# A change to a kernel

A Trainium2 kernel in raw Bass. Each change is traced through the code before it is run; then its result is given, and at the end why.

## The inputs

From the reference program:

~~~python
kernel_name = 'mk_conv_preact_d4_conv_nhwc128_r2_9071e2'
~~~

The reference program's inputs, by name, type and shape:

~~~text
x: float32 [16, 48, 48, 64]
L0_conv_Wf: float32 [64, 132]
L0_conv_bf: float32 [132]
L0_conv_k0: float32 [3, 3, 1, 64]
L0_conv_k1: float32 [5, 5, 1, 64]
L0_conv_k2: float32 [7, 7, 1, 64]
L0_conv_Wh: float32 [64, 64]
L0_conv_bh: float32 [64]
L0_conv_gamma: float32 [64]
L0_conv_beta: float32 [64]
L0_conv_Wp: float32 [64, 64]
L0_conv_bp: float32 [64]
L1_conv_ln_w: float32 [64]
L1_conv_ln_b: float32 [64]
L1_conv_w1: float32 [512, 64]
L1_conv_w2: float32 [64, 256]
L2_conv_A_kernel: float32 [64, 7, 7]
L2_conv_B_kernel: float32 [64, 7, 7]
L2_conv_gate_A_kernel: float32 [64, 7, 7]
L2_conv_gate_B_kernel: float32 [64, 7, 7]
L2_conv_W_out: float32 [64, 64]
L2_conv_b_out: float32 [64]
L3_conv_kernel: float32 [3, 3, 64, 64]
L3_conv_bias: float32 [64]
L3_conv_offset_w: float32 [3, 3, 64, 18]
L3_conv_offset_b: float32 [18]
~~~

## The kernel

This version passes the check below. Parts that the changes do not touch are left out, as marked.

~~~python
import concourse.bass as bass
from concourse import mybir
from collections import namedtuple
from contextlib import ExitStack
FP32 = mybir.dt.float32
BF16 = mybir.dt.bfloat16
I32 = mybir.dt.int32
U32 = mybir.dt.uint32
ALU = mybir.AluOpType
ACT = mybir.ActivationFunctionType
AX = mybir.AxisListType
B, H, W, C = 16, 48, 48, 64
HW = H * W
PITCH = W + 4
PP = PITCH + W
NR = H // 2
# ... lines 17 to 20 left out
ORG = 50
# ... lines 22 to 25 left out
TL0 = sum(ND0) * PITCH
ZL0 = ORG + (sum(ND0) + 1) * PITCH + 50
ND2 = 10
TL2 = 3 * ND2 * PITCH
ZL2 = ORG + (3 * ND2 + 1) * PITCH + 50
TAB = (H + 1) * (W + 1)
class Link:
    def __init__(self, eng, sem, per):
        self.eng, self.sem, self.per, self.base, self.n = eng, sem, per, 0, 0
    def image(self, index):
        assert self.n in (0, self.per), (self.n, self.per)
        self.base, self.n = index * self.per, 0
# ... lines 38 to 41 left out
def halves(ap):
    return ap[0:W], ap[PITCH:PP]
# ... lines 44 to 52 left out
class Tensors:
    def __init__(self, nc, ctx, ins, out):
        def sb(name, shape, dt=FP32):
            return ctx.enter_context(nc.sbuf_tensor(name, shape, dt))
# ... lines 57 to 64 left out
        self.ident = sb("ident", [128, 128])
# ... lines 66 to 87 left out
def apv(t, offset, dims):
    return bass.AP(t.tensor, t.offset + offset, dims)
def phase_prep(nc, T):
    I = T.ins
    with ExitStack() as ctx:
        def sb(name, shape, dt=FP32):
            return ctx.enter_context(nc.sbuf_tensor(name, shape, dt))
        S = sems(nc, ctx, "p_load p_taps p_const p_dve p_pe p_zero p_pad p_toep")
# ... lines 96 to 120 left out
        zpad = sb("zpad", [128, (W + 1) * 2 * C])
        ps = ctx.enter_context(nc.psum_tensor("ps", [128, 512], FP32))
        psb = ctx.enter_context(nc.psum_tensor("psb", [128, 8, 128], BF16))
        psc = ctx.enter_context(nc.psum_tensor("psc", [128, 8, 128], BF16))
# ... lines 125 to 151 left out
        def _(sp):
            for dst, src in taps:
                with nc.allow_non_contiguous_dma(reason="few weights"):
                    sp.dma_start(dst, src).then_inc(S.p_taps, 16)
            sp.wait_ge(S.p_const, 1)
            for dst, src in loads:
                with nc.allow_non_contiguous_dma(reason="few weights"):
                    sp.dma_start(dst, src).then_inc(S.p_load, 16)
            sp.wait_ge(S.p_const, 1)
            for i in range(7):
                h = (i - 3) % H
                slot, par = ((h - (H - 4)) // 2) % (H // 2), h % 2
                for j in range(7):
                    p = par * PITCH + W - 1 - (j - 3) % W
# ... lines 166 to 171 left out
            zv = zpad[0:1, :].rearrange("p (x k c) -> p x k c", x=W + 1, k=2)
            for table in T.table:
                t6 = table.rearrange("(b y x) (k c) -> b y x k c", b=1, y=H + 1, x=W + 1, k=4)
                with nc.allow_non_contiguous_dma(reason="borders"):
                    sp.dma_start(t6[:, 0, :, 0:2, :], zv).then_inc(S.p_pad, 16)
                    sp.dma_start(t6[:, H, :, 2:4, :], zv).then_inc(S.p_pad, 16)
                    for k in range(4):
                        y, x = (1 if k < 2 else 0), (0 if k % 2 == 0 else W)
# ... lines 180 to 185 left out
        def _(pool):
# ... lines 187 to 196 left out
            nc.gpsimd.memset(T.ident[:, :], 0.0).then_inc(S.p_const, 1)
            pool.wait_ge(S.p_const, 2)
            nc.gpsimd.affine_select(out=T.ident[:, :], in_=T.ident[:, :], compare_op=ALU.not_equal, fill=1.0,
                                    base=0, pattern=[[-1, 128]], channel_multiplier=1).then_inc(S.p_const, 1)
            nc.gpsimd.affine_select(out=T.mirror[:, :], in_=T.mirror[:, :], compare_op=ALU.not_equal, fill=1.0,
                                    base=1 - W, pattern=[[1, PP]], channel_multiplier=1).then_inc(S.p_const, 1)
            pool.wait_ge(S.p_const, 4)
            nc.gpsimd.affine_select(out=T.mirror[:, :], in_=T.mirror[:, :], compare_op=ALU.not_equal, fill=1.0,
                                    base=-(2 * PITCH + W - 1), pattern=[[1, PP]], channel_multiplier=1)
            nc.gpsimd.affine_select(out=T.onesp[:, :], in_=T.onesp[:, :], compare_op=ALU.is_ge, fill=0.0,
                                    base=W - 1, pattern=[[0, PP]], channel_multiplier=-1)
            nc.gpsimd.affine_select(out=side[:, :], in_=side[:, :], compare_op=ALU.is_ge, fill=0.0,
                                    base=-PITCH, pattern=[[0, PP]], channel_multiplier=1).then_inc(S.p_const, 1)
# ... lines 210 to 212 left out
        def _(dve):
# ... lines 214 to 224 left out
            for l, k in enumerate(KS0):
# ... lines 226 to 228 left out
                dst = apv(z0[:, :], ORG + r0 * PITCH - flip * pad, [[p0, C], [-PITCH, k], [flip, k]])
                v.tensor_copy(dst, kt[l][:, :, :])
            for s in range(3):
                tap = k2[:, s, :].rearrange("p (i j) -> p i j", j=7)
                r0 = s * ND2 + 5 - 3
                for ver, (j0, n, sh) in enumerate(((0, 0, 0), (0, 3, W), (4, 3, -W))):
                    dst = apv(z2[:, :, :], ver * ZL2 + ORG + r0 * PITCH + 3, [[p2, C], [PITCH, 7], [-1, 7]])
                    v.tensor_copy(dst, tap)
                    if n:
                        dst = apv(z2[:, :, :], ver * ZL2 + ORG + r0 * PITCH + 3 - j0 - sh, [[p2, C], [PITCH, 7], [-1, n]])
                        v.tensor_copy(dst, tap[:, :, j0:j0 + n])
# ... lines 240 to 243 left out
            link(v.tensor_copy(T.identb[:, :], T.ident[:, :]))
# ... lines 245 to 279 left out
            for t in range(2):
# ... lines 281 to 283 left out
                for k in range(3):
                    link(v.tensor_copy(T.w2q[:, k, t, :], psc[:, 2 * k + t, 0:C]))
        @block.tensor
        def _(pe):
# ... lines 288 to 291 left out
            for t in range(2):
# ... lines 293 to 295 left out
                for k in range(3):
                    last = nc.tensor.transpose(psc[:, 2 * k + t, 0:C], parts2[:, k, 128 * t:128 * t + 128], T.identb[0:C, 0:C])
            last.then_inc(S.p_pe, 1)
class GroupNorm:
    def __init__(self, nc, ctx, T, np_, tiles, tag, sq=None):
        def sb(name, shape):
            return ctx.enter_context(nc.sbuf_tensor(tag + name, shape, FP32))
        self.nc, self.T, self.np_, self.tiles = nc, T, np_, tiles
# ... lines 304 to 311 left out
        self.squared, self.reduced, self.summed, self.var, self.rstd = \
            [ctx.enter_context(nc.semaphore(tag + n)) for n in ("squared", "reduced", "summed", "var", "rstd")]
    def act_square(self, act, xs, n):
        act.wait_ge(self.reduced, n + 1)
        self.nc.scalar.activation(self.sq, xs, ACT.Square).then_inc(self.squared, 1)
    def pe_sum(self, pe, n):
        pe.wait_ge(self.reduced, n + 2)
        self.nc.tensor.matmul(self.ps[:, :], (self.T.onesp if self.np_ == PP else self.T.onesg)[:, :], self.red[:, :],
                              start=True, stop=True).then_inc(self.summed, 1)
    def pool_rstd(self, pool, n):
        pool.wait_ge(self.var, n + 1)
        self.nc.gpsimd.tensor_tensor(self.rs[:, :], self.m2[:, :], self.T.mhalf[0:self.np_, :], ALU.pow).then_inc(self.rstd, 1)
    def dve_stats(self, dve, link, xs, n):
        self.dve_sums(dve, xs, n)
        self.dve_var(dve, link, n)
        self.dve_scale(dve, link, n)
    def dve_sums(self, dve, xs, n):
        v = self.nc.vector
        v.tensor_reduce(self.red[:, 0:C], xs.rearrange("p j c -> p c j"), AX.X, ALU.add)
        dve.wait_ge(self.squared, n + 1)
        v.tensor_reduce(self.red[:, C:2 * C], self.sq.rearrange("p j c -> p c j"), AX.X, ALU.add).then_inc(self.reduced, 1)
    def dve_var(self, dve, link, n):
        v = self.nc.vector
        dve.wait_ge(self.summed, n + 1)
        link(v.tensor_reduce(self.ms[:, :], self.ps[:, :].rearrange("p (g t) -> p g t", t=2), AX.X, ALU.add))
        mean, sqm = self.ms[:, 0:NG], self.ms[:, NG:C]
        link(v.tensor_tensor(self.m2[:, :], mean, mean, ALU.mult))
        link(v.scalar_tensor_tensor(self.m2[:, :], self.m2[:, :], -1.0, sqm, ALU.mult, ALU.add))
        v.tensor_scalar(self.m2[:, :], self.m2[:, :], 0.0, 1e-5, ALU.max, ALU.add).then_inc(self.var, 1)
    def dve_scale(self, dve, link, n):
        v = self.nc.vector
        mean = self.ms[:, 0:NG]
        dve.wait_ge(self.rstd, n + 1)
        g2 = [self.np_, NG, 2]
        v.tensor_copy(self.a[:, :].rearrange("p (g t) -> p g t", t=2), bc(self.rs[:, :], g2, 2))
        link(v.scalar_tensor_tensor(self.d[:, :].rearrange("p (g t) -> p g t", t=2), bc(mean, g2, 2), -1.0,
                                    bc(self.rs[:, :], g2, 2), ALU.mult, ALU.mult))
    def rows(self, ap):
        return bc(ap[:, :], [self.np_, self.tiles, C], 1)
def pair_dma(nc, eng, tile, dram, n, sem, load):
    for h, part in enumerate(halves(tile)):
        side = dram[bass.ds(n, 1), h, :, :, :].rearrange("a w r c -> (a w) r c")
        with nc.allow_non_contiguous_dma(reason="256-byte rows"):
            eng.dma_start(part, side).then_inc(sem, 16) if load else eng.dma_start(side, part).then_inc(sem, 16)
def phase_a(nc, T):
    xd = T.ins["x"].rearrange("b (r h) w c -> b h w r c", h=2)
    qd = T.q.rearrange("b (r h w) c -> b h w r c", h=2, w=W)
    with ExitStack() as ctx:
        def sb(name, shape, dt=FP32):
            return ctx.enter_context(nc.sbuf_tensor("a_" + name, shape, dt))
        QG, CG = 8, 6
        S = sems(nc, ctx, "a_x_in0 a_x_in1 a_x_used a_ones a_xn a_dve a_xt_full a_xt_free a_q_full a_c_full a_q_free a_c_free a_q_ready a_q_out0 a_q_out1")
# ... lines 364 to 370 stand in the diff
        pst = [ctx.enter_context(nc.psum_tensor(f"a_pst{k}", [C + 1, 4, PP], FP32)) for k in range(2)]
        psq = [ctx.enter_context(nc.psum_tensor(f"a_psq{k}", [PP, QG, C], FP32)) for k in range(3)]
        psc = [ctx.enter_context(nc.psum_tensor(f"a_psc{k}", [PP, CG, C + 4], FP32)) for k in range(2)]
# ... lines 374 to 393 stand in the diff
                sp.wait_ge(q_out[u], 32 * B // 2)
        @block.gpsimd
# ... lines 396 to 402 stand in the diff
        def _(act):
# ... lines 404 to 414 stand in the diff
                        for h in (0, PITCH):
                            dst = apv(xm[:, :, :], 4 * g * PP + h + W - 1, [list(xm[:, :, :].ap[0]), [PP, 4], [-1, W]])
                            last = nc.scalar.activation(dst, pst[g % 2][:, :, h:h + W], ACT.Copy)
                        last.then_inc(S.a_xt_free, 1)
                    for g in range(NR // QG):
                        act.wait_ge(S.a_q_full, n * (NR // QG) + g + 1)
# ... lines 421 to 426 stand in the diff
            dve.sem_inc(gn.reduced, 1)
# ... lines 428 to 457 stand in the diff
                    for k in range(QG):
                        last = nc.tensor.matmul(psq[g][:, k, :], xt[:, QG * g + k, :], T.wf[:, 0:C], start=True, stop=True)
                    last.then_inc(S.a_q_full, 1)
                for g in range(NR // CG):
                    pe.wait_ge(S.a_c_free, n * (NR // CG) + g + 1)
                    for k in range(CG):
# ... lines 464 to 469 stand in the diff
    return last
def toeplitz(t, d):
    return t[:, d * PITCH:d * PITCH + PP]
def phase_b(nc, T):
    HALO = 2
    WB = NR + 2 * HALO
    NS = 4
    with ExitStack() as ctx:
        def sb(name, shape, dt=FP32):
            return ctx.enter_context(nc.sbuf_tensor("b_" + name, shape, dt))
        S = sems(nc, ctx, "b_zero b_in0 b_c0 b_c1 b_c2 b_g0 b_g1 b_g2 b_acc b_dve b_t_free b_mean b_ctx b_mir "
                          "b_t_in0 b_t_in1 b_t_in2 b_t_in3")
        t_in = (S.b_t_in0, S.b_t_in1, S.b_t_in2, S.b_t_in3)
        tt = [sb(f"t{k}", [PP, TL0]) for k in range(NS)]
        b0 = [sb(f"x0_{k}", [PP, B, WB]) for k in range(2)]
        b1 = [sb(f"x1_{k}", [PP, B, WB]) for k in range(NS)]
        b2 = [sb(f"x2_{k}", [PP, B, WB]) for k in range(NS)]
        b3 = [sb(f"x3_{k}", [PP, B, NR]) for k in range(2)]
        tmp = sb("tmp", [PP, B, NR])
        csum = sb("csum", [PP, C, B])
        ps = [[ctx.enter_context(nc.psum_tensor(f"b_ps{l}{k}", [PP, B, NR], FP32)) for k in range(2)] for l in range(3)]
        psm = ctx.enter_context(nc.psum_tensor("b_psm", [PP, B, NR], FP32))
        psg = ctx.enter_context(nc.psum_tensor("b_psg", [C, B], FP32))
        block = ctx.enter_context(nc.Block())
        mid = slice(HALO, HALO + NR)
        def steps(eng, body):
            for c in range(NS):
                body(c, c, (True, c >= 1, c >= 2))
            with eng.Fori(1, C // NS) as i:
                for k in range(NS):
                    body(NS * i + k, k, (True, True, True))
            for c in (C, C + 1):
                body(c, c % NS, (False, c == C, True))
        @block.sync
        def _(sp):
            def load(c, k):
                sp.wait_ge(S.b_t_free, c + 1)
                for hi in range(2):
                    src = bass.AP(T.zl0.tensor, T.zl0.offset + ORG + PITCH * (1 - hi) - (W - 1) + c * ZL0, [[1, W], [1, TL0]])
                    sp.dma_start(halves(tt[k])[hi][:, :], src).then_inc(t_in[k], 16)
            sp.wait_ge(S.b_zero, 2 + 3 * NS)
            with sp.Fori(0, C // NS) as i:
                for k in range(NS):
                    load(NS * i + k, k)
        @block.gpsimd
        def _(pool):
# ... lines 516 to 519 left out
            with pool.Fori(0, C // 2) as i:
                for k in range(2):
                    c = 2 * i + k
                    pool.wait_ge(S.b_c0, c + 1)
                    src = T.R[:, bass.ds(c, 1), :].rearrange("p a (b r) -> p (a b) r", b=B)
                    nc.gpsimd.tensor_copy(b0[k][:, :, mid], src).then_inc(S.b_in0, 1)
        @block.tensor
        def _(pe):
# ... lines 528 to 556 left out
            with pe.Fori(1, C // NS) as i:
# ... lines 558 to 567 left out
        def _(act):
            act.wait_ge(S.b_zero, 2 + 3 * NS)
            def body(c, k, on):
                for l in range(3):
# ... lines 572 to 576 left out
                    dst = ((b1[kk], b2[kk])[l][:, :, mid] if l < 2 else b3[kk % 2][:, :, :])
                    nc.scalar.activation(dst, ps[l][kk % 2][:, :, :], ACT.Gelu).then_inc((S.b_g0, S.b_g1, S.b_g2)[l], 1)
# ... lines 579 to 582 left out
        def _(dve):
            link = Link(dve, S.b_dve, 4)
            dve.sem_inc(S.b_acc, NS)
            def one(c, k):
                link.image(c)
                rc = T.R[:, bass.ds(c, 1), :].rearrange("p a (b r) -> p (a b) r", b=B)
                gate = [T.R[:, C + l, :].rearrange("p (b r) -> p b r", b=B) for l in range(3)]
                dve.wait_ge(S.b_g2, c + 1)
                nc.vector.tensor_reduce(csum[:, bass.ds(c, 1), :].rearrange("p a b -> p (a b)"), b3[k % 2][:, :, :], AX.X, ALU.add).then_inc(S.b_mean, 1)
# ... lines 592 to 597 left out
            with dve.Fori(0, C // NS) as i:
                for k in range(NS):
                    one(NS * i + k, k)
def phase_c(nc, T):
    lay = "b (r h w) c -> b h w r c"
    xd = T.ins["x"].rearrange("b (r h) w c -> b h w r c", h=2)
    qd = T.q.rearrange(lay, h=2, w=W)
    od = T.x1.rearrange(lay, h=2, w=W)
    with ExitStack() as ctx:
        def sb(name, shape, dt=FP32):
            return ctx.enter_context(nc.sbuf_tensor("c_" + name, shape, dt))
        S = sems(nc, ctx, "c_in0 c_in1 c_ones c_cs c_cs_used c_t_full c_t_free c_gw c_gwc c_gwr c_m_full c_m_free c_xo c_sq "
                          "c_var c_rstd c_dve c_aug c_u_full c_u_free c_o_full c_o_free c_x1 c_out0 c_out1")
        cin, cout = (S.c_in0, S.c_in1), (S.c_out0, S.c_out1)
        xs = sb("xs", [PP, 2, NR, C])
        qs = sb("qs", [PP, 2, NR, C])
# ... lines 614 to 616 left out
        xt = sb("xt", [C + 1, NR, PP])
# ... lines 618 to 622 left out
        pst = [ctx.enter_context(nc.psum_tensor(f"c_pst{k}", [C + 2, 4, PP], FP32)) for k in range(2)]
        psm = [ctx.enter_context(nc.psum_tensor(f"c_psm{k}", [PP, 8, C], FP32)) for k in range(3)]
        psw = ctx.enter_context(nc.psum_tensor("c_psw", [PP, C], FP32))
# ... lines 626 to 628 left out
        def _(sp):
            def load(n, u, first):
                if not first:
                    sp.wait_ge(cout[u], 32 * half[0])
                for dst, src in ((xs, xd), (qs, qd)):
                    pair_dma(nc, sp, dst[:, u, :, :], src, n, cin[u], True)
            def store(n, u):
                sp.wait_ge(S.c_x1, n + 1)
                pair_dma(nc, sp, xs[:, u, :, :], od, n, cout[u], False)
            half = [None]
            sp.wait_ge(S.c_ones, 1)
            load(0, 0, True)
            load(1, 1, True)
            with sp.Fori(1, B // 2) as i:
                half[0] = i
                store(2 * i - 2, 0)
                load(2 * i, 0, False)
                store(2 * i - 1, 1)
                load(2 * i + 1, 1, False)
            store(B - 2, 0)
            store(B - 1, 1)
# ... lines 650 to 652 left out
        def _(pool):
            nc.gpsimd.memset(xs[:, :, :, :], 0.0)
            nc.gpsimd.memset(gw[:, :], 0.0)
            nc.gpsimd.memset(qs[:, :, :, :], 0.0).then_inc(S.c_ones, 1)
            nc.gpsimd.memset(cs[:, :, 1:2], 1.0).then_inc(S.c_ones, 1)
            with pool.Fori(0, B) as n:
                pool.wait_ge(S.c_cs_used, n + 1)
                src = T.R[:, :, bass.ds(n * NR, NR)].rearrange("p c r -> p r c")
# ... lines 661 to 665 left out
        def _(pe):
            pe.sem_inc(S.c_cs_used, 1)
            pe.wait_ge(S.c_ones, 2)
            with pe.Fori(0, B // 2) as i:
                for u in range(2):
# ... lines 671 to 674 left out
                    for g in range(GT):
                        pe.wait_ge(S.c_t_free, 2 * n * GT + g + 1)
                        for k in range(4):
                            last = nc.tensor.transpose(pst[g % 2][:, k, :], cs[:, 4 * g + k, :], T.ident[0:PP, 0:PP])
# ... lines 679 to 689 left out
                    for g in range(GT):
                        pe.wait_ge(S.c_t_free, (2 * n + 1) * GT + g + 1)
                        for k in range(4):
                            last = nc.tensor.transpose(pst[g % 2][0:C + 1, k, :], xo[:, 4 * g + k, :], T.ident[0:PP, 0:PP])
                        last.then_inc(S.c_t_full, 1)
                    for g in range(GM):
                        pe.wait_ge(S.c_t_free, (2 * n + 1) * GT + 2 * g + 4)
                        pe.wait_ge(S.c_m_free, (2 * n + 1) * GM + g + 1)
                        for k in range(8):
                            last = nc.tensor.matmul(psm[g][:, k, :], xt[:, 8 * g + k, :], T.wp[:, :], start=True, stop=True)
                        last.then_inc(S.c_m_full, 1)
        @block.scalar
        def _(act):
            act.sem_inc(S.c_t_free, 2)
            act.wait_ge(S.c_ones, 1)
            with act.Fori(0, B // 2) as i:
                for u in range(2):
                    n = 2 * i + u
                    nc.scalar.activation(gw[0:C, 0:1], T.gt[:, bass.ds(n, 1)], ACT.Copy).then_inc(S.c_gwc, 1)
                    act.wait_ge(S.c_gw, n + 1)
                    nc.scalar.activation(T.wh[0:1, u, :], psw[0:1, :], ACT.Copy).then_inc(S.c_gwr, 1)
                    for g in range(GT):
                        act.wait_ge(S.c_t_full, 2 * n * GT + g + 1)
                        nc.scalar.activation(ct[:, 4 * g:4 * g + 4, :], pst[g % 2][:, :, :], ACT.Copy).then_inc(S.c_t_free, 1)
                    act.wait_ge(S.c_xo, n + 1)
                    nc.scalar.activation(sq[:, :, :], xo[:, :, 0:C], ACT.Square).then_inc(S.c_sq, 1)
                    for g in range(GT):
                        act.wait_ge(S.c_t_full, (2 * n + 1) * GT + g + 1)
                        nc.scalar.activation(xt[:, 4 * g:4 * g + 4, :], pst[g % 2][0:C + 1, :, :], ACT.Copy).then_inc(S.c_t_free, 1)
        @block.vector
        def _(dve):
# ... lines 721 to 723 left out
            with dve.Fori(0, B // 2) as i:
                for u in range(2):
                    n = 2 * i + u
                    link.image(n)
                    dve.wait_ge(cin[u], 64 * (i + 1))
                    for g in range(GM):
                        dve.wait_ge(S.c_m_full, 2 * n * GM + g + 1)
                        last = v.tensor_tensor(xo[:, 8 * g:8 * g + 8, 0:C], qs[:, u, 8 * g:8 * g + 8, :], psm[g][:, :, :], ALU.mult)
# ... lines 732 to 743 left out
                    for g in range(GM):
# ... lines 745 to 747 left out
                        last = v.tensor_tensor(xs[:, u, 8 * g:8 * g + 8, :], xs[:, u, 8 * g:8 * g + 8, :], t, ALU.add)
# ... lines 749 to 752 left out
def phase_l1(nc, T):
    sd, od = (t.rearrange("b (j p) c -> b p j c", p=128) for t in (T.x1, T.x2))
    with ExitStack() as ctx:
        def sb(name, shape, dt=FP32):
            return ctx.enter_context(nc.sbuf_tensor("l_" + name, shape, dt))
        S = sems(nc, ctx, "l_in0 l_in1 l_dve l_xn l_sqh l_var l_rstd l_hq l_ht_full l_tr_free l_tr_full l_ab_full l_relu l_g "
                          "l_gq l_o_full l_o_free l_x2 l_out0 l_out1 l_v l_e l_vv")
        lin, lout = (S.l_in0, S.l_in1), (S.l_out0, S.l_out1)
        gn = GroupNorm(nc, ctx, T, 128, J, "l_gn_")
        F = 4 * C
        xs = sb("xs", [128, 2, J, C])
        xn = sb("xn", [128, J, C])
# ... lines 765 to 785 left out
        def _(sp):
            def load(n, u):
                with nc.allow_non_contiguous_dma(reason="256-byte rows"):
                    sp.dma_start(xs[:, u, :, :], sd[bass.ds(n, 1), :, :, :].rearrange("a p j c -> (a p) j c")).then_inc(lin[u], 16)
            def store(n, u):
                sp.wait_ge(S.l_x2, n + 1)
                with nc.allow_non_contiguous_dma(reason="256-byte rows"):
                    sp.dma_start(od[bass.ds(n, 1), :, :, :].rearrange("a p j c -> (a p) j c"), xs[:, u, :, :]).then_inc(lout[u], 16)
            load(0, 0)
            load(1, 1)
            with sp.Fori(1, B // 2) as i:
                for u in range(2):
                    store(2 * i - 2 + u, u)
                    sp.wait_ge(lout[u], 16 * i)
                    load(2 * i + u, u)
            store(B - 2, 0)
            store(B - 1, 1)
# ... lines 803 to 805 left out
        def _(pool):
            with pool.Fori(0, B) as n:
                gn.pool_rstd(pool, n)
# ... lines 809 to 811 left out
        def _(pe):
            with pe.Fori(0, B // 2) as i:
                for u in range(2):
                    n = 2 * i + u
                    gn.pe_sum(pe, n)
# ... lines 817 to 845 left out
        def _(act):
            act.sem_inc(S.l_tr_free, 2)
            with act.Fori(0, B // 2) as i:
                for u in range(2):
                    n = 2 * i + u
                    act.wait_ge(lin[u], 16 * (i + 1))
                    gn.act_square(act, xs[:, u, :, :], n)
                    act.wait_ge(S.l_xn, n + 1)
                    nc.scalar.activation(ex[:, :, :], xn[:, :, :], ACT.Square).then_inc(S.l_sqh, 1)
                    for k in range(J // 6):
                        act.wait_ge(S.l_tr_full, n * NT + k + 1)
                        nc.scalar.activation(ht[:, 6 * k:6 * k + 6, :], ptr[(u * NT + k) % 2][:, :, :], ACT.Copy).then_inc(S.l_tr_free, 1)
# ... lines 858 to 861 left out
                    for k in range(J // 3):
                        act.wait_ge(S.l_tr_full, n * NT + J // 6 + k + 1)
                        nc.scalar.activation(gt[:, 3 * k:3 * k + 3, :, :].rearrange("p j a t -> p (j a) t"), ptr[(u * NT + J // 6 + k) % 2][:, :, :], ACT.Copy).then_inc(S.l_tr_free, 1)
        @block.vector
        def _(dve):
            v = nc.vector
            link = Link(dve, S.l_dve, 35)
            dve.sem_inc(gn.reduced, 1)
# ... lines 870 to 877 left out
            with dve.Fori(0, B // 2) as i:
                for u in range(2):
                    n = 2 * i + u
                    link.image(n)
                    dve.wait_ge(lin[u], 16 * (i + 1))
                    gn.dve_stats(dve, link, xs[:, u, :, :], n)
                    shape = [128, J, C]
                    link(v.tensor_tensor(xn[:, :, :], xs[:, u, :, :], gn.rows(gn.a), ALU.mult))
                    v.tensor_tensor(xn[:, :, :], xn[:, :, :], gn.rows(gn.d), ALU.add).then_inc(S.l_xn, 1)
                    dve.wait_ge(S.l_xn, n + 1)
                    v.tensor_reduce(s1[:, :], xn[:, :, :], AX.X, ALU.add)
# ... lines 889 to 894 left out
                    link(v.tensor_tensor(xn[:, :, :], xn[:, :, :], bc(s1[:, :], shape, 2), ALU.subtract))
                    dve.wait_ge(S.l_rstd, n + 1)
                    link(v.tensor_tensor(xn[:, :, :], xn[:, :, :], bc(rs[:, :], shape, 2), ALU.mult))
                    link(v.tensor_tensor(xn[:, :, :], xn[:, :, :], bc(T.lnw[:, :], shape, 1), ALU.mult))
                    link(v.tensor_tensor(xn[:, :, :], xn[:, :, :], bc(T.lnb[:, :], shape, 1), ALU.add))
                    link(v.tensor_reduce(am[:, :], xn[:, :, :], AX.X, ALU.max, apply_absolute_value=True))
# ... lines 901 to 903 left out
                    link(v.tensor_tensor(xn[:, :, :], xn[:, :, :], bc(fs[:, :], shape, 2), ALU.mult))
                    quantise(xn[:, :, :], ex[:, :, :], hq[:, :, 0, :])
# ... lines 906 to 918 left out
                    for k in range(J // 6):
# ... lines 920 to 922 left out
                        v.tensor_tensor(xs[:, u, 6 * k:6 * k + 6, :], xs[:, u, 6 * k:6 * k + 6, :], t, ALU.add).then_inc(S.l_o_free, 1)
# ... lines 924 to 926 left out
def phase_d0(nc, T):
    sd = T.x2.rearrange("b (r h w) c -> b h w r c", h=2, w=W)
    with ExitStack() as ctx:
        def sb(name, shape, dt=FP32):
            return ctx.enter_context(nc.sbuf_tensor("n_" + name, shape, dt))
        S = sems(nc, ctx, "n_in0 n_in1 n_used n_zero n_dve n_scaled n_done")
        x_in = (S.n_in0, S.n_in1)
        gn = GroupNorm(nc, ctx, T, PP, NR, "n_gn_")
        xs = sb("xs", [PP, 2, NR, C])
# ... lines 936 to 938 left out
        def _(sp):
            sp.wait_ge(S.n_zero, 1)
            with sp.Fori(0, B // 2) as i:
                for u in range(2):
                    sp.wait_ge(S.n_used, 2 * i + u + 1)
                    pair_dma(nc, sp, xs[:, u, :, :], sd, 2 * i + u, x_in[u], True)
        @block.gpsimd
        def _(pool):
            nc.gpsimd.memset(xs[:, :, :, :], 0.0).then_inc(S.n_zero, 1)
            with pool.Fori(0, B) as n:
                gn.pool_rstd(pool, n)
        @block.scalar
        def _(act):
            with act.Fori(0, B // 2) as i:
                for u in range(2):
                    act.wait_ge(x_in[u], 32 * (i + 1))
                    gn.act_square(act, xs[:, u, :, :], 2 * i + u)
        @block.vector
        def _(dve):
            link = Link(dve, S.n_dve, 4)
            dve.sem_inc(gn.reduced, 1)
            dve.sem_inc(S.n_used, 2)
            with dve.Fori(0, B // 2) as i:
                for u in range(2):
                    n = 2 * i + u
                    link.image(n)
                    dve.wait_ge(x_in[u], 32 * (i + 1))
                    gn.dve_stats(dve, link, xs[:, u, :, :], n)
                    nc.vector.tensor_tensor(xa[:, u, :, :], xs[:, u, :, :], gn.rows(gn.a), ALU.mult).then_inc(S.n_used, 1)
                    dve.wait_ge(S.n_used, n + 3)
                    dst = T.R[:, 0:C, bass.ds(n * NR, NR)].rearrange("p c r -> p r c")
                    nc.vector.tensor_tensor(dst, xa[:, u, :, :], gn.rows(gn.d), ALU.add).then_inc(S.n_done, 1)
        @block.tensor
        def _(pe):
            with pe.Fori(0, B) as n:
                gn.pe_sum(pe, n)
def phase_d(nc, T):
# ... lines 976 to 978 left out
    with ExitStack() as ctx:
        def sb(name, shape, dt=FP32):
            return ctx.enter_context(nc.sbuf_tensor("d_" + name, shape, dt))
        S = sems(nc, ctx, "d_zero d_t_in0 d_t_in1 d_t_used d_st d_conv d_ps_free d_e d_bt d_sp d_dve d_at d_ea d_h d_abs d_exp d_exp2")
        t_in = (S.d_t_in0, S.d_t_in1)
        tt = [sb(f"t{k}", [PP, 3, ND2 * PITCH]) for k in range(2)]
# ... lines 985 to 998 left out
        def _(sp):
            sp.wait_ge(S.d_zero, 2)
            with sp.Fori(0, C // 2) as i:
                for k in range(2):
                    c = 2 * i + k
                    sp.wait_ge(S.d_t_used, c + 1)
                    for hi in range(2):
                        for ver, w0, nw in ((0, 3, W - 6), (1, 0, 3), (2, W - 3, 3)):
                            src = bass.AP(T.zl2.tensor, T.zl2.offset + c * (3 * ZL2) + ver * ZL2 + ORG + PITCH * (1 - hi) - (W - 1) + w0,
                                          [[1, nw], [1, TL2]])
                            dst = halves(tt[k])[hi][w0:w0 + nw, :, :].rearrange("p s t -> p (s t)")
                            sp.dma_start(dst, src).then_inc(t_in[k], 16)
        @block.gpsimd
        def _(pool):
            for k in range(2):
                nc.gpsimd.memset(tt[k][:, :, :], 0.0).then_inc(S.d_zero, 1)
            with pool.Fori(0, C // 2) as i:
                for k in range(2):
                    c = 2 * i + k
                    pool.wait_ge(S.d_t_used, c + 1)
                    src = T.R[:, bass.ds(c, 1), :].rearrange("p a (b r) -> p (a b) r", b=B)
# ... lines 1020 to 1023 left out
        def _(pe):
            pe.sem_inc(S.d_t_used, 2)
            with pe.Fori(0, C // 2) as i:
# ... lines 1027 to 1040 left out
        def _(act):
            with act.Fori(0, C // 2) as i:
# ... lines 1043 to 1058 left out
        def _(dve):
# ... lines 1060 to 1063 left out
            with dve.Fori(0, C // 2) as i:
                for k in range(2):
                    c = 2 * i + k
                    link.image(c)
# ... lines 1068 to 1070 left out
                    ap = T.apatch[:, bass.ds(c, 1), :].to_broadcast([PP, B, AR])
# ... lines 1072 to 1090 left out
                    rc = T.R[:, bass.ds(c, 1), :].rearrange("p a (b r) -> p (a b) r", b=B)
# ... lines 1092 to 1096 left out
def phase_e(nc, T):
    x2d = T.x2.rearrange("b (r h w) c -> b h w r c", h=2, w=W)
    x3d = T.x3.rearrange("b (r h w) c -> b h w r c", h=2, w=W)
# ... lines 1100 to 1102 left out
    KK, PAD = 9, W
    NI = J * KK * 2
    NBUF = 2
    with ExitStack() as ctx:
        def sb(name, shape, dt=FP32):
            return ctx.enter_context(nc.sbuf_tensor("e_" + name, shape, dt))
        S = sems(nc, ctx, "e_x2_in e_x3_out e_xr_in e_table e_out e_zero e_dve e_hs e_hs_used e_t_full e_t_free e_m_full e_x3 e_xn "
                          "e_idx e_idx_used e_w e_iota e_sv e_m_free "
                          "e_add e_sum e_g0a e_g0b e_g1a e_g1b e_vw e_v_full e_v_free e_o_full e_o_free e_ot e_xdup e_grid e_sp_go e_pool_go")
        gin = ((S.e_g0a, S.e_g0b), (S.e_g1a, S.e_g1b))
        PARTS = ((0, 4), (4, KK))
        xs = T.R[:, C:C + 4, :].rearrange("p a n -> p (a n)").rearrange("p (r c) -> p r c", c=C)
        hs = sb("hs", [PP, NR, C + 1])
        xn = sb("xn", [PP, NR, 2, C])
        gn = GroupNorm(nc, ctx, T, PP, NR, "e_gn_", sq=xn[:, :, 1, :])
# ... lines 1118 to 1137 left out
        psv = [ctx.enter_context(nc.psum_tensor(f"e_psv{k}", [128, 4, 128], FP32)) for k in range(2)]
        psw = ctx.enter_context(nc.psum_tensor("e_psw", [128, 2, 128], FP32))
# ... lines 1140 to 1144 left out
        def _(sp):
            def first(n, nu):
                pair_dma(nc, sp, xs[:, :, :], x2d, n, S.e_x2_in, True)
                sp.wait_ge(S.e_x3, n + 1)
                sp.sem_inc(S.e_sp_go, 1)
                pair_dma(nc, sp, xs[:, :, :], x3d, n, S.e_x3_out, False)
                sp.wait_ge(S.e_xn, n + 1)
                sp.sem_inc(S.e_sp_go, 1)
                for dy in range(2):
                    for dx in range(2):
                        for h, part in enumerate(halves(xn)):
                            y0 = h - dy + 1
                            dst = tab[nu][1 - dx:1 - dx + W, y0:y0 + 2 * NR - 1:2, (2 * dy + dx) * C:(2 * dy + dx + 1) * C]
                            with nc.allow_non_contiguous_dma(reason="256-byte rows"):
                                sp.dma_start(dst, part[:, :, 0, :]).then_inc(S.e_table, 16)
# ... lines 1160 to 1164 left out
            def second(n):
                sp.wait_ge(S.e_ot, n + 1)
                sp.sem_inc(S.e_sp_go, 1)
                with nc.allow_non_contiguous_dma(reason="256-byte rows"):
                    sp.dma_start(outd[bass.ds(n, 1), :, :, :].rearrange("a p j c -> (a p) j c"), xr[:, :, :]).then_inc(S.e_out, 16)
            def residual(n):
                with nc.allow_non_contiguous_dma(reason="256-byte rows"):
                    sp.dma_start(xr[:, :, :], x3t[bass.ds(n, 1), :, :, :].rearrange("a p j c -> (a p) j c")).then_inc(S.e_xr_in, 16)
            sp.sem_inc(S.e_sv, 1)
            sp.wait_ge(S.e_zero, 1)
            def image(n, nu):
                first(n + 1, 1 - nu)
                second(n)
                sp.wait_ge(S.e_out, 16 * (n + 1))
                sp.sem_inc(S.e_sp_go, 1)
                residual(n + 1)
            first(0, 0)
            residual(0)
            with sp.Fori(0, B // 2 - 1) as i:
                for u in range(2):
                    image(2 * i + u, u)
            image(B - 2, 0)
# ... lines 1187 to 1189 left out
        def _(pool):
            nc.gpsimd.memset(xs[:, :, :], 0.0)
# ... lines 1192 to 1200 left out
            def image(n, nu, ahead):
                pool.wait_ge(S.e_idx, n + 1)
                pool.wait_ge(S.e_sv, n + 2)
                pool.sem_inc(S.e_pool_go, 1)
                for j in range(J):
                    k = j % NBUF
                    for part, (q0, q1) in enumerate(PARTS):
                        pool.wait_ge(S.e_vw, 2 * (n * J + j) + 1 + part)
                        pool.sem_inc(S.e_pool_go, 1)
                        for q in range(q0, q1):
                            off = bass.IndirectOffsetOnAxis(ap=idx[:, nu, j * KK + q:j * KK + q + 1], axis=0)
                            nc.gpsimd.indirect_dma_start(gb[k][:, 4 * q:4 * q + 4, :].rearrange("p a c -> p (a c)"), None, T.table[nu], off)\
                                .then_inc(gin[k][part], 16)
                    if ahead and j == 5:
                        gn.pool_rstd(pool, n + 1)
            gn.pool_rstd(pool, 0)
            with pool.Fori(0, B // 2 - 1) as i:
                for u in range(2):
                    image(2 * i + u, u, True)
            image(B - 2, 0, True)
            image(B - 1, 1, False)
        @block.tensor
        def _(pe):
# ... lines 1224 to 1226 left out
            def piece(n, j):
# ... lines 1228 to 1230 left out
                if j < 2:
                    if j == 0:
                        pe.wait_ge(S.e_hs, n + 1)
                    for g in range(GT // 2 * j, GT // 2 * (j + 1)):
                        p = bank(g)
                        for k in range(4):
                            last = nc.tensor.transpose(p[0:C + 1, k * PP:(k + 1) * PP], hs[:, 4 * g + k, :], T.ident[0:PP, 0:PP])
                        last.then_inc(S.e_t_full, 1)
                if j == 2:
# ... lines 1240 to 1247 left out
                    gn.pe_sum(pe, n)
                if j == 7:
                    pe.wait_ge(S.e_xdup, n + 1)
                    for g in range(GT):
                        p = bank(GT + GM + g)
                        for k in range(4):
                            last = nc.tensor.transpose(p[:, k * PP:(k + 1) * PP], xn[:, 4 * g + k, :, :].rearrange("p a c -> p (a c)"), T.ident[0:PP, 0:PP])
                        last.then_inc(S.e_t_full, 1)
                if 8 <= j < 16:
# ... lines 1257 to 1259 left out
                    for t in range(J * (j - 8) // 8, J * (j - 7) // 8):
                        o = psx[(XG - 1) % 2][:, 18 * t:18 * t + 18]
                        for dy in range(3):
                            t0 = PAD + 128 * t + (dy - 1) * W
# ... lines 1264 to 1268 left out
            def image(n, nu, ahead):
                for j in range(J):
                    k = j % 2
                    pe.wait_ge(S.e_sum, n * J + j + 1)
                    pe.wait_ge(S.e_v_free, n * J + j + 1)
                    for q in range(5):
                        nq = min(2, KK - 2 * q)
                        dst = psv[k][:, q, :] if q < 4 else psw[0:C, k, :]
                        last = nc.tensor.transpose(dst, sm[:, 2 * q:2 * q + nq, :].rearrange("p a c -> p (a c)"), T.ident[:, :])
                    last.then_inc(S.e_v_full, 1)
                    if ahead:
                        piece(n + 1, j)
                    pe.wait_ge(S.e_v_free, n * J + j + 3)
                    if j % 6 == 0:
                        pe.wait_ge(S.e_o_free, n * (J // 6) + j // 6 + 1)
                    o = pso[(3 * nu + j // 6) % 2][:, j % 6, :]
                    for q in range(4):
                        nc.tensor.matmul(o, vt[:, q, :], T.wk[:, q, :], start=(q == 0), stop=False)
                    last = nc.tensor.matmul(o, vt5[:, :], T.wk5[:, :], start=False, stop=True)
                    if j % 6 == 5:
                        last.then_inc(S.e_o_full, 1)
            for j in range(J):
                piece(0, j)
            with pe.Fori(0, B // 2 - 1) as i:
                for u in range(2):
                    image(2 * i + u, u, True)
            image(B - 2, 0, True)
            image(B - 1, 1, False)
        @block.scalar
        def _(act):
# ... lines 1299 to 1301 left out
            def piece(n, j):
                if j == 0:
                    act.wait_ge(S.e_hs_used, n + 1)
                    src = T.R[:, 0:C, bass.ds(n * NR, NR)].rearrange("p c r -> p r c")
                    nc.scalar.activation(hs[:, :, 0:C], src, ACT.Copy).then_inc(S.e_hs, 1)
                if j < 2:
                    for x in range(GT // 2 * j, GT // 2 * (j + 1)):
                        act.wait_ge(S.e_t_full, n * XG + x + 1)
                        for h in (0, PITCH):
                            dst = apv(ht[:, :, :], 4 * x * PP + h + W - 1, [list(ht[:, :, :].ap[0]), [PP, 4], [-1, W]])
                            src = psx[x % 2][0:C + 1, 0:4 * PP].rearrange("p (t w) -> p t w", w=PP)[:, :, h:h + W]
                            last = nc.scalar.activation(dst, src, ACT.Copy)
                        last.then_inc(S.e_t_free, 1)
                if j == 2:
# ... lines 1316 to 1318 left out
                    gn.act_square(act, xs[:, :, :], n)
# ... lines 1320 to 1335 left out
            def image(n, nu, ahead):
                for j in range(J):
                    k = j % 2
                    act.wait_ge(S.e_v_full, n * J + j + 3)
                    nc.scalar.activation(vt[:, :, :], psv[k][:, :, :], ACT.Copy)
                    nc.scalar.activation(vt5[0:C, :], psw[0:C, k, :], ACT.Copy).then_inc(S.e_v_free, 1)
                    if ahead:
                        piece(n + 1, j)
# ... lines 1344 to 1351 left out
        def _(dve):
            v = nc.vector
            link = Link(dve, S.e_grid, 0)
            dve.sem_inc(gn.reduced, 1)
# ... lines 1356 to 1390 left out
            def normalise(n):
                dve.wait_ge(S.e_sv, n + 1)
                link(v.tensor_tensor(xn[:, :, 0, :], xs[:, :, :], gn.rows(gn.a), ALU.mult))
                v.tensor_tensor(xn[:, :, 0, :], xn[:, :, 0, :], gn.rows(gn.d), ALU.add).then_inc(S.e_xn, 1)
                dve.wait_ge(S.e_xn, n + 1)
                v.tensor_copy(xn[:, :, 1, :], xn[:, :, 0, :]).then_inc(S.e_xdup, 1)
# ... lines 1397 to 1415 left out
            def image(n, nu, ahead):
                for j in range(J):
                    k = j % NBUF
                    for part, (k0, k1) in enumerate(PARTS):
                        dve.wait_ge(gin[k][part], (n * (J // NBUF) + j // NBUF + 1) * (k1 - k0) * 16)
                        w = cw[:, nu, j, k0:k1, :]
                        dst = vw[:, :, k0:k1, :].rearrange("p a k c -> p k a c")
                        v.tensor_tensor(dst, gb[k][:, 4 * k0:4 * k1, :].rearrange("p (k a) c -> p k a c", a=4),
                                        bc(w, [128, k1 - k0, 4, C], 3), ALU.mult).then_inc(S.e_vw, 1)
                    dve.wait_ge(S.e_vw, 2 * (n * J + j + NBUF + 1))
                    v.tensor_tensor(vw[:, 0:2, :, :], vw[:, 0:2, :, :], vw[:, 2:4, :, :], ALU.add).then_inc(S.e_add, 1)
                    dve.wait_ge(S.e_v_full, n * J + j + 2)
                    dve.wait_ge(S.e_add, n * J + j + 1)
                    v.tensor_tensor(sm[:, :, :], vw[:, 0, :, :], vw[:, 1, :, :], ALU.add).then_inc(S.e_sum, 1)
                    dve.wait_ge(S.e_sum, n * J + j + 1)
                    if j % 6 == 0 and j:
                        result(n, nu, j // 6 - 1)
                    if ahead:
                        piece(n + 1, 1 - nu, j)
                result(n, nu, J // 6 - 1)
                dve.sem_inc(S.e_ot, 1)
# ... lines 1437 to 1452 left out
        T = Tensors(nc, ctx, ins, out)
# ... lines 1454 to 1482 left out
~~~

## The check

Each version is built for the chip and then run in the instruction-level simulator with its race detector on. The run must end, and the outputs must be finite and agree with the reference within bounds. A version can fail by a data race, a semaphore race, a deadlock, NaN or inf, wrong values, a read of memory that it has not written, or a refusal by the build. The simulator fills memory that was never written with NaN and refuses most reads of bytes that still belong to an earlier tile.

## Change 1, to the kernel above

~~~diff
--- before.py
+++ after.py
@@ -364,7 +364,7 @@
         x_in, q_out = (S.a_x_in0, S.a_x_in1), (S.a_q_out0, S.a_q_out1)
         gn = GroupNorm(nc, ctx, T, PP, NR, "a_gn_")
         xs = sb("xs", [PP, 2, NR, C])
-        xn = sb("xn", [PP, NR, C + 1])
+        xn = sb("xn", [PP, 2, NR, C + 1])
         xt = sb("xt", [C + 1, NR, PP])
         xm = sb("xm", [C + 1, NR, PP])
         qs = sb("qs", [PP, 2, NR, C])
@@ -374,20 +374,19 @@
         block = ctx.enter_context(nc.Block())
         @block.sync
         def _(sp):
-            def load(n, i, u):
+            def load(n, u):
                 sp.wait_ge(S.a_x_used, n + 1)
                 pair_dma(nc, sp, xs[:, u, :, :], xd, n, x_in[u], True)
             def store(n, u):
                 sp.wait_ge(S.a_q_ready, n + 1)
                 pair_dma(nc, sp, qs[:, u, :, :], qd, n, q_out[u], False)
             sp.wait_ge(S.a_ones, 1)
-            load(0, 0, 0)
+            load(0, 0)
+            load(1, 1)
             with sp.Fori(0, B // 2 - 1) as i:
-                load(2 * i + 1, i, 1)
-                store(2 * i, 0)
-                load(2 * i + 2, i + 1, 0)
-                store(2 * i + 1, 1)
-            load(B - 1, B // 2 - 1, 1)
+                for u in range(2):
+                    load(2 * i + u + 2, u)
+                    store(2 * i + u, u)
             store(B - 2, 0)
             store(B - 1, 1)
             for u in range(2):
@@ -396,7 +395,7 @@
         def _(pool):
             nc.gpsimd.memset(xs[:, :, :, :], 0.0).then_inc(S.a_ones, 1)
             nc.gpsimd.memset(xm[:, :, :], 0.0)
-            nc.gpsimd.memset(xn[:, :, C:C + 1], 1.0).then_inc(S.a_ones, 1)
+            nc.gpsimd.memset(xn[:, :, :, C:C + 1], 1.0).then_inc(S.a_ones, 1)
             with pool.Fori(0, B) as n:
                 gn.pool_rstd(pool, n)
         @block.scalar
@@ -404,11 +403,10 @@
             act.sem_inc(S.a_xt_free, 2)
             act.wait_ge(S.a_ones, 2)
             act.sem_inc(S.a_q_free, 3)
-            with act.Fori(0, B // 2) as i:
-                for u in range(2):
-                    n = 2 * i + u
-                    act.wait_ge(x_in[u], 32 * (i + 1))
-                    gn.act_square(act, xs[:, u, :, :], n)
+            def square(n, i, u):
+                act.wait_ge(x_in[u], 32 * (i + 1))
+                gn.act_square(act, xs[:, u, :, :], n)
+            def products(n, u):
                     for g in range(NR // 4):
                         act.wait_ge(S.a_xt_full, n * (NR // 4) + g + 1)
                         nc.scalar.activation(xt[:, 4 * g:4 * g + 4, :], pst[g % 2][:, :, :], ACT.Copy)
@@ -421,6 +419,15 @@
                         nc.scalar.activation(qs[:, u, QG * g:QG * g + QG, :], psq[g][:, :, :], ACT.Copy).then_inc(S.a_q_free, 1)
                     act.wait_ge(S.a_q_free, 3 + (n + 1) * (NR // QG))
                     act.sem_inc(S.a_q_ready, 1)
+            square(0, 0, 0)
+            with act.Fori(0, B // 2 - 1) as i:
+                square(2 * i + 1, i, 1)
+                products(2 * i, 0)
+                square(2 * i + 2, i + 1, 0)
+                products(2 * i + 1, 1)
+            square(B - 1, B // 2 - 1, 1)
+            products(B - 2, 0)
+            products(B - 1, 1)
         @block.vector
         def _(dve):
             link = Link(dve, S.a_dve, 5)
@@ -428,30 +435,39 @@
             dve.sem_inc(S.a_x_used, 2)
             dve.sem_inc(S.a_c_free, 2)
             dve.wait_ge(S.a_ones, 2)
-            with dve.Fori(0, B // 2) as i:
-                for u in range(2):
-                    n = 2 * i + u
-                    link.image(n)
-                    dve.wait_ge(x_in[u], 32 * (i + 1))
-                    gn.dve_stats(dve, link, xs[:, u, :, :], n)
-                    link(nc.vector.tensor_tensor(xn[:, :, 0:C], xs[:, u, :, :], gn.rows(gn.a), ALU.mult))
-                    nc.vector.tensor_tensor(xn[:, :, 0:C], xn[:, :, 0:C], gn.rows(gn.d), ALU.add).then_inc(S.a_xn, 1)
-                    dve.wait_ge(S.a_xn, n + 1)
-                    dve.sem_inc(S.a_x_used, 1)
-                    for g in range(NR // CG):
-                        dve.wait_ge(S.a_c_full, n * (NR // CG) + g + 1)
-                        dst = T.R[:, :, bass.ds(n * NR + CG * g, CG)].rearrange("p c r -> p r c")
-                        nc.vector.tensor_copy(dst, psc[g % 2][:, :, :]).then_inc(S.a_c_free, 1)
+            def normalise(n, i, u):
+                link.image(n)
+                dve.wait_ge(x_in[u], 32 * (i + 1))
+                gn.dve_stats(dve, link, xs[:, u, :, :], n)
+                xu = xn[:, u, :, 0:C]
+                link(nc.vector.tensor_tensor(xu, xs[:, u, :, :], gn.rows(gn.a), ALU.mult))
+                dve.sem_inc(S.a_x_used, 1)
+                nc.vector.tensor_tensor(xu, xu, gn.rows(gn.d), ALU.add).then_inc(S.a_xn, 1)
+            def copies(n):
+                for g in range(NR // CG):
+                    dve.wait_ge(S.a_c_full, n * (NR // CG) + g + 1)
+                    dst = T.R[:, :, bass.ds(n * NR + CG * g, CG)].rearrange("p c r -> p r c")
+                    nc.vector.tensor_copy(dst, psc[g % 2][:, :, :]).then_inc(S.a_c_free, 1)
+            normalise(0, 0, 0)
+            with dve.Fori(0, B // 2 - 1) as i:
+                normalise(2 * i + 1, i, 1)
+                copies(2 * i)
+                normalise(2 * i + 2, i + 1, 0)
+                copies(2 * i + 1)
+            normalise(B - 1, B // 2 - 1, 1)
+            copies(B - 2)
+            copies(B - 1)
         @block.tensor
         def _(pe):
-            with pe.Fori(0, B) as n:
-                gn.pe_sum(pe, n)
+            def image(n, u, ahead):
                 pe.wait_ge(S.a_xn, n + 1)
                 for g in range(NR // 4):
                     pe.wait_ge(S.a_xt_free, n * (NR // 4) + g + 1)
                     for k in range(4):
-                        last = nc.tensor.transpose(pst[g % 2][:, k, :], xn[:, 4 * g + k, :], T.ident[0:PP, 0:PP])
+                        last = nc.tensor.transpose(pst[g % 2][:, k, :], xn[:, u, 4 * g + k, :], T.ident[0:PP, 0:PP])
                     last.then_inc(S.a_xt_full, 1)
+                if ahead:
+                    gn.pe_sum(pe, n + 1)
                 pe.wait_ge(S.a_xt_free, (n + 1) * (NR // 4) + 2)
                 for g in range(NR // QG):
                     pe.wait_ge(S.a_q_free, n * (NR // QG) + g + 1)
@@ -464,6 +480,12 @@
                         nc.tensor.matmul(psc[g % 2][:, k, 0:C], xm[:, CG * g + k, :], T.wf[:, C:2 * C], start=True, stop=True)
                         last = nc.tensor.matmul(psc[g % 2][:, k, C:C + 4], xt[:, CG * g + k, :], T.wf[:, 2 * C:132], start=True, stop=True)
                     last.then_inc(S.a_c_full, 1)
+            gn.pe_sum(pe, 0)
+            with pe.Fori(0, B // 2 - 1) as i:
+                image(2 * i, 0, True)
+                image(2 * i + 1, 1, True)
+            image(B - 2, 0, True)
+            image(B - 1, 1, False)
 def conv_mms(nc, ps, lhs_of, rhs_of, reach):
     for k, off in enumerate(range(-reach, reach + 1)):
         last = nc.tensor.matmul(ps, lhs_of(off), rhs_of(off), start=(k == 0), stop=(off == reach))
~~~

### Trace

1. The diff, hunk by hunk.
 - `xn` goes from `[PP, NR, C + 1]` to `[PP, 2, NR, C + 1]`.
 - SP: `load` drops `i`. Images 0 and 1 are loaded first, then the order is load(n+2), store(n).
 - Pool: the ones memset covers both `xn` slots.
 - ACT: `square(n+1)` is placed before `products(n)`, over `sq`, `x_in`, `xt`, `xm` and `qs`.
 - DVE: `normalise(n+1)` is placed before `copies(n)`. `a_x_used` rises after the multiply, and the wait on `a_xn` is gone.
 - PE: transposes read `xn[:, u, ...]`. `pe_sum(n+1)` sits after the transposes of n.

2. Space and operands. `xn` grows by 24·65·4 = 6240 bytes per partition. The other allocations cannot all be added up from the printed lines, and the growth is small. `xn[:, u, 4*g+k, :]` is 65 contiguous fp32 on PP = 100 partitions, the same operand form as before. The memset writes column C of both slots, and DVE waits `a_ones` 2 before it raises `a_xn`, so PE sees the ones. No fault here.

3. Loading `xs`. Does load(n+2) overwrite a slot still being read? `a_x_used` starts at 2. load(0) waits 1, load(1) waits 2, load(2) waits 3, load(15) waits 16. The third increment follows the linked multiply of image 0, the last reader of `xs[0]` on DVE. ACT's reader is `square(0)`, and `dve.wait_ge(self.squared, n + 1)` precedes that multiply. The add reads only `xu` and `gn.d`. The definition of the link call is left out, but the add itself already depended on it. Closed. The wait `x_in[u] >= 32 * (i + 1)` also precedes any load n+2, so increments of two loads never mix.

4. Link counts. `dve_var` has three links, `dve_scale` one and the multiply one, making five. `link.image` is called with 0, 2i+1, 2i+2 and 15, and each call sees `n` as 0 or 5. The bases 0, 5, ... 75 follow the image order. Closed.

5. GroupNorm buffers. `square(1)` waits `reduced` 2, reached when the second reduction of image 0 ends, so `sq` is free. `pe_sum(n+1)` waits `reduced` n+3. It writes `gn.ps` after DVE's linked read for n, because `dve_sums(n+1)` follows it. `red` is rewritten only after `summed` n+1. `gn.a` and `gn.d` for n+1 are written after the linked steps of `dve_var(n+1)`, which come after the add of n in Vector's strict FIFO with completed waits between. Closed.

6. `xn` slots. `normalise(2)` writes slot 0. Before it, `copies(0)` waits for all four `a_c_full` groups of image 0, which PE raises after the transposes of image 0. In the middle trip i = 3, `normalise(8)` follows `copies(6)`. At the end, `normalise(15)` follows `copies(13)`. Closed.

7. `xt` and `xm`. ACT overwrites them for n+1 after `a_xt_full`. Those transposes follow the c matmuls of n on PE, and the Trainium skill (TensorE page) states that matmuls complete in program order. Closed by `last.then_inc(S.a_xt_full, 1)`.

8. Deadlock. PE in image n needs `a_xt_free` from `products(n)`, which follows `square(n+1)`. That needs load(n+1) and `reduced` n+2, both available from `normalise(n)` and earlier. `pe_sum(n+1)` needs `dve_sums(n+1)`, which needs `square(n+1)`, already issued. `dve_var(n+1)` then gets `summed`. SP holds load(n+3) behind store(n), and store(n) needs `products(n)`, which needs only load(n+1). No cycle. At the tail, `image(15)` does no sum, and sums 0 to 15 match 16 `pool_rstd` calls.

9. PSUM. `pst`, `psq` and `psc` keep their hand-offs. DVE copies of n can run beside transposes of n+1, but those touch different tensors. `a_c_free` counts 2 plus 4 per image, as before.

10. `qs`. ACT writes `qs[:, u]` for n+2 while store(n) may still read that slot. Who waits for `q_out[u]`? The ACT body is fully printed: it waits on `a_xt_full`, `a_q_full` and `a_q_free`. The only wait on `q_out` is SP's final `sp.wait_ge(q_out[u], 32 * B // 2)`. In the earlier version, what stood between the store and the reuse? SP order was load(1), store(0), load(2), store(1), ..., load(14), store(13), load(15). Image n+2 could not be processed until load(n+2), issued behind store(n) on the same queue. The only connection was therefore queue position plus the later load's `x_in`. By the Trainium skill's DMA page, completion is not FIFO per issuing engine, so this is weak on the chip, but it is the only chain in the code.

11. Does that chain survive? The new order is load(2), store(0), load(3), store(1), load(4), ... `products(2)` now follows `square(3)`, which waits for load(3), issued behind store(0). Middle trip: `products(8)` follows `square(9)`, which waits for load(9), behind store(6). `products(9)` follows `square(10)` and load(10), behind store(7). So even with the load moved ahead of its store, the one-image lookahead rebuilds the chain inside the loop.

12. The tail. SP's last trip, i = 6, issues load(14), store(12), load(15), store(13), then store(14) and store(15) follow. ACT runs `square(15, 7, 1)`, `products(14, 0)`, `products(15, 1)`. `products(14)` reuses slot 0 after load(15), behind store(12), so it keeps the chain. `products(15)` reuses slot 1, read by store(13). The latest load is load(15), issued before store(13), and no load 16 exists. ACT's other waits come from PE and itself. PE depends on `a_xn`, `a_xt_free`, `a_q_free`, `a_c_free`, `a_ones` through `a_xn`, and `reduced`, DVE on `x_in`, PE, ACT and Pool. None depends on SP having passed store(13). Previously load(15) followed store(13), so this pair had the chain and now has none. `a_q_ready` lets SP issue store(13), but nothing returns to ACT.

13. Values. In ordinary timing store(13) would finish while image 14 is processed, so output values would probably stay right. The fault is an unordered DMA read of `qs[:, 1]` against ACT's write for image 15.

14. Weighing. Every other moved access closes. The read by store(13) against the write by `products(15)` has no happens-before path, not even that of queue position. A detector that accepted the old chain through the queue should report this one. The uncertainty is whether the detector judges this pair by order or by actual overlap in time. The forecast is a data race on `qs` at the last image.

Verdict before the run: it fails with a data race (chance of passing: 38 in 100).

### Result

The version failed with a data race.

~~~text
RaceCondition: Single-core race (core 0)
WRITE(a_qs) without proper synchronization with prior op READ(a_qs) that updates a_q_out1 to 208, but this WRITE only waited on a_q_out1 >= 192. The prior op is SDMA packets on HWDGE queue of SP (qSPDynamicHW) engines 0,1,2,3,4,5,6,7,8,9,10,11,12,13,14,15 (#151 on engine 0).
Prior Instruction I-415 :  SP DMACopy out=[dt.float32@q_all_set:R[SP_tmp_413][[64, 48], [6144, 24], [1, 64]], R64[SP_bcreg1_lo:SP_bcreg1_hi]] in=[dt.float32@a_qs_set+1536:[[3072, 48], [64, 24], [1, 64]], R64[SP_bcreg1_lo:SP_bcreg1_hi]] queue=qSPDynamicHW mode=Copy oob_is_err=True cce_op=AluOpType.bypass single_packet=False ant_dge_precooked=True  update:S[a_q_out1]+=16
Current Instruction I-656 : ACT Activation wait:S[a_q_full]>=46 out=[dt.float32@a_qs_set+1536:[[3072, 100], [1, 512]]] in=[dt.float32@a_psq0_set:[[512, 100], [1, 512]], 0, 1, 0] func=ActivationFunctionType.Copy  update:S[a_q_free]++1
~~~

## Trying a fix

Step 12 found this: `a_q_full` >= 46 is image 15, group 0; `a_q_out1` 208 is the first half of store(13), while 192 covers only store(11). ACT needs the full 224 before `products(B - 1, 1)`, the sole printed reuse without a chain.

~~~diff
--- before.py
+++ after.py
@@ -428,4 +428,5 @@
             square(B - 1, B // 2 - 1, 1)
             products(B - 2, 0)
+            act.wait_ge(q_out[1], 32 * (B // 2 - 1))
             products(B - 1, 1)
         @block.vector
~~~

Seven stores from slot 1, images 1 to 13, add 32 each, so 224 means that both halves of store(13) have ended. The next increments belong to store(15), which follows `a_q_ready` 16 and thus this wait. No deadlock: SP needs `a_q_ready` 14 and load(15), both independent of `products(15)`. Image 14 keeps its chain through load(15). A second fault behind the first is possible but unlikely, as the report came at the last image. Chance of passing: 91 in 100.

The patched version passed the check.

The run confirms the cause: with the wait the race is gone, and no second fault showed (the patched version was not run on a chip). The patch cures the fault and keeps the whole change. It gives up one overlap: the `xt` and `xm` copies of image 15 now wait for store(13) too, though only the `qs` writes need to. The cause's "192 covers only store(11)" is loose: 192 covers six stores, those of images 1, 3, 5, 7, 9 and 11.

## Why change 1 failed

The deciding rule is about one ring, that is one queue of one DMA engine: a later packet's write comes after an earlier packet's read, while nothing is ordered across engines. Before the change the final load stood behind store(13) on SP's queue, and `x_in` carried that order to ACT. With no later load to wait for, the store's own semaphore gives it at the full count, where the Trainium skill's DMA page states that all data has landed. The failing version can therefore corrupt the stored rows on a chip (not run).

The trace in hindsight. The forecast was right. Steps 10 to 12 decided it: they found the missing `q_out` wait, followed the queue chain through the loop and placed its end at store(13) against `products(15)`.

Step 10 calls the old chain "weak on the chip" because completion is not FIFO. That rule does not break it: the chain needs only the store's reads to come before the later load's writes. Within a ring that order holds, and the load and the store both split 48 partitions, so they likely use the same 16 engines.

Two side claims are false. Step 10 says of the ACT body "it waits on `a_xt_full`, `a_q_full` and `a_q_free`"; ACT also waits on `a_ones`, `x_in` and `reduced`. Step 12 says "ACT's other waits come from PE and itself"; `square(15, 7, 1)` also waits `reduced` 16, which DVE raises. None of these waits depends on store(13), so the finding holds.

Steps 3, 4 and 5 rest partly on the left-out link helper, and step 13 on guessed timing. The result settles step 14's doubt about whether the checker flags the pair, and the patched version's pass shows that a wait at the last image is enough for the check.

To carry over. When loads are moved ahead of stores on one DMA queue, find what tells the engine that refills the store's buffer that the store has finished reading it, and test the last images, where no later load remains. A wait on the store's full semaphore count gives that order; so does a wait for a later load on the same queue that runs on every engine the store used.
